# A change to a kernel

A Trainium2 kernel in raw Bass. Each change is traced through the code before it is run; then its result is given, and at the end why.

## The inputs

The reference program's inputs, by name, type and shape:

~~~text
x: float32 [8, 256, 256]
ctx_1024: float32 [8, 256, 256]
L0_attn_Wq: float32 [256, 256]
L0_attn_Wk: float32 [256, 256]
L0_attn_Wv: float32 [256, 256]
L0_attn_conv_q: float32 [256, 4]
L0_attn_conv_k: float32 [256, 4]
L0_attn_conv_v: float32 [256, 4]
L0_attn_Wb: float32 [256, 4]
L0_attn_fir_s: float32 [256, 3]
L0_attn_fir_m: float32 [256, 15]
L0_attn_fir_l: float32 [256, 64]
L0_attn_gW1: float32 [5376, 512]
L0_attn_gb1: float32 [512]
L0_attn_gW2: float32 [512, 20]
L0_attn_gb2: float32 [20]
L0_attn_log_tau: float32 [4]
L0_attn_eps_logit: float32 [4, 5]
L0_attn_norm_w: float32 [64]
L0_attn_Wo: float32 [256, 256]
L0_xattn_q_w: float32 [256, 256]
L0_xattn_q_b: float32 [256]
L0_xattn_k_w: float32 [256, 256]
L0_xattn_k_b: float32 [256]
L0_xattn_v_w: float32 [256, 256]
L0_xattn_v_b: float32 [256]
L0_xattn_o_w: float32 [256, 256]
L0_xattn_o_b: float32 [256]
L0_ffn_gate_w: float32 [256, 8]
L0_ffn_exp_gate: float32 [8, 256, 352]
L0_ffn_exp_up: float32 [8, 256, 352]
L0_ffn_exp_down: float32 [8, 352, 256]
L0_ffn_sh_gate: float32 [2, 256, 352]
L0_ffn_sh_up: float32 [2, 256, 352]
L0_ffn_sh_down: float32 [2, 352, 256]
~~~

## The kernel

This version passes the check below. Parts that the changes do not touch are left out, as marked.

~~~python
from collections import namedtuple
from contextlib import ExitStack
import concourse.bass as bass
from concourse import mybir
F32 = mybir.dt.float32
U32 = mybir.dt.uint32
I32 = mybir.dt.int32
F32R = mybir.dt.float32r
ALU = mybir.AluOpType
ACT = mybir.ActivationFunctionType
AX = mybir.AxisListType
P = 128
B, T, D = 8, 256, 256
# ... lines 14 to 18 left out
CH = 32
# ... lines 20 to 23 left out
NPATH = NF + 2
# ... lines 25 to 28 left out
XH, XD = 16, 16
XG = XH // NCH
NE, NSH, FF = 8, 2, 352
FT = [(0, 128), (128, 128), (256, 96)]
TG = 512
NTOK = B * T
STRIDE = NTOK + P
NB = 2 * NTOK // P + NE - 1
NROWS = 2 * NTOK + NB * P
XW = D + 4
C_ID, C_E0, C_W0, C_DW = D, D + 1, D + 2, D + 3
PAD_ID = 1.0e6
N_KEPT = 3 * NTOK // P * D + 5 * TT * D
STOP = object()
class Signal:
    def __init__(self, handle, base=0):
        self.handle, self.base, self.made = handle, base, 0
    def up(self, n=1):
        self.made += n
        return self.handle, n
# ... lines 49 to 51 left out
    def wait_ge(self, signal, n):
        value = signal.base + n
        if n > 0 and self.known.get(signal.handle.num, 0) < value:
            self.known[signal.handle.num] = value
            self.eng.wait_ge(signal.handle, value)
    def tick(self, signal):
        self.latest = signal, signal.made + 1
        return signal.up()
    def in_turn(self):
        if self.latest:
            self.wait_ge(*self.latest)
class Program:
    def __init__(self, nc, ctx):
        self.nc, self.ctx = nc, ctx
        self.pe, self.act, self.dve, self.pool, self.sp = (
            Eng(e) for e in (nc.tensor, nc.scalar, nc.vector, nc.gpsimd, nc.sync))
        self.free, self.count = [], 0
# ... lines 69 to 77 left out
    def signals(self, phase, names, pairs=""):
        made = [self.counter() for _ in names.split()] + [[self.counter(), self.counter()] for _ in pairs.split()]
        return namedtuple(phase, names.split() + pairs.split())(*made)
    def leave(self, signals):
        for s in signals:
            self.free += s if isinstance(s, list) else [s]
    def meet(self, landed):
        nc = self.nc
        for signal in landed:
            self.sp.wait_ge(signal, signal.made)
        for e in (nc.tensor, nc.scalar, nc.vector, nc.gpsimd, nc.sync):
            e.drain().then_inc(*self.met.up())
        self.meetings += 1
        for e in (self.pe, self.act, self.dve, self.pool, self.sp):
            e.wait_ge(self.met, 5 * self.meetings)
            e.latest = None
def interleave(parts):
    parts = list(parts)
    while parts:
        parts = [g for g in parts if next(g, STOP) is not STOP]
def weave(stages, n, before={}, beside={}):
    for s in range(n + len(stages) - 1):
        if s in before:
# ... lines 101 to 109 stand in the diff
def batch(dram, b):
    return dram.rearrange("b (t p) d -> p b t d", p=P)[:, b]
def flat(t):
    return t.rearrange("p a b -> p (a b)")
def heads(t):
    return t.rearrange("p t (h d) -> p t h d", h=H)
HS = [slice(0, DH), slice(DH, P)]
class Env:
    pass
def make_constants(pg, env):
    G, pool = pg.nc.gpsimd, pg.pool
    sb = env.sb
    s = pg.signals("Constants", "mask")
    env.constant = s.mask
    env.ident = sb("ident", [P, P])
    env.causal = sb("causal", [P, P])
    env.exponent = sb("exponent", [P, 2, 40])
    env.extra_row = sb("extra_row", [P, NCH])
# ... lines 128 to 130 left out
    G.affine_select(out=env.ident[:], in_=env.ident[:], compare_op=ALU.not_equal, fill=1.0, base=0, pattern=[[-1, P]],
                    channel_multiplier=1).then_inc(*pool.tick(s.mask))
# ... lines 133 to 135 left out
    G.affine_select(out=env.causal[:], in_=env.causal[:], compare_op=ALU.is_ge, fill=0.0, base=0, pattern=[[1, P]],
                    channel_multiplier=-1).then_inc(*pool.tick(s.mask))
# ... lines 138 to 143 left out
    G.affine_select(out=env.extra_row[:], in_=env.extra_row[:], compare_op=ALU.not_equal, fill=1.0, base=-XD,
                    pattern=[[-CH, NCH]], channel_multiplier=1).then_inc(*pool.tick(s.mask))
def place_counts(env):
    sb = env.sb
    env.expert_no = sb("expert_no", [P, NE])
# ... lines 149 to 155 stand in the diff
    env.counted = s.made
    pool.in_turn()
    G.memset(env.ones[:], 1.0).then_inc(*pool.tick(s.made))
    pool.in_turn()
    G.iota(env.row_no[:], [[P, TT]], base=0, channel_multiplier=1, allow_small_or_imprecise_dtypes=True).then_inc(*pool.tick(s.made))
    pool.in_turn()
    G.iota(env.block_no[:], [[1, NB]], base=0, channel_multiplier=0, allow_small_or_imprecise_dtypes=True).then_inc(*pool.tick(s.made))
    for e in range(NE):
        pool.in_turn()
        G.memset(env.expert_no[:, e:e + 1], float(e)).then_inc(*pool.tick(s.made))
# ... lines 166 to 173 left out
def views(room, at, size, pattern, count=1, **sizes):
    made = [room[:, at + i * size:at + (i + 1) * size].rearrange(pattern, **sizes) for i in range(count)]
    return made if count > 1 else made[0]
def phase_project_invert_and_fir(pg, a, env):
    nc, pe, act, dve, pool, sp = pg.nc, pg.pe, pg.act, pg.dve, pg.pool, pg.sp
    V, S, G = nc.vector, nc.scalar, nc.gpsimd
# ... lines 180 to 182 left out
    with ExitStack() as mem:
        def sb(n, shape, dt=F32):
            return mem.enter_context(nc.sbuf_tensor(n, shape, dt))
# ... lines 186 to 194 left out
        rows = views(room0, 0, n_rows, "p (n c) -> p n c", 2, n=NPATH)
# ... lines 196 to 200 left out
        xT = views(room1, n_raw + 2 * n_tok + 2 * n_x, n_x, "p (k t) -> p k t", k=KT)
# ... lines 202 to 224 left out
        for i, (lo, hi) in enumerate(((1.0 / DH, 1.0 / DH), (1.0 / DH, 1.0))):
            V.memset(sel[i][:], 0.0).then_inc(*s.sel_zero.up())
            dve.wait_ge(s.sel_zero, i + 1)
            for n in range(NPATH):
                r = n * ROW % CH
                V.memset(sel[i][0:DH, n, r:r + 1], lo).then_inc(*s.sel_made.up())
                V.memset(sel[i][DH:P, n, r + 1:r + 2], hi).then_inc(*s.sel_made.up())
        for e in (pe, act, dve):
            e.wait_ge(env.constant, env.constant.made)
        act.wait_ge(s.raw_zero, 1)
        def sp_weights():
            for w, src in zip((*W, wb), (a["Wq"], a["Wk"], a["Wv"], a["Wb"])):
                nc.sync.dma_start(w[:], src.rearrange("(k p) n -> p k n", p=P)).then_inc(*s.weights.up(16))
            for j, src in enumerate((a["conv_q"], a["conv_k"], a["conv_v"])):
                nc.sync.dma_start(taps[:, j], src.rearrange("(k p) i -> p k i", p=P)).then_inc(*s.weights.up(16))
            sp.wait_ge(s.wpad_zero, 1)
            for f, n_taps in enumerate(FIRS):
                nc.sync.dma_start(wpad[:, :, f, P - n_taps:P],
                                  a[f"fir{f}"].rearrange("(k p) i -> p k i", p=P)).then_inc(*s.wpad.up(16))
# ... lines 244 to 581 left out
        weave([idle, dve_project, dve_normalise], B, beside={last: dve_invert(0)})
# ... lines 583 to 586 left out
    env.sp_inverses, env.sp_late_hank, env.sp_stage, env.projected = sp_inverses, sp_late_hank, sp_stage, s
def sp_hank(pg, env, sl, at_a_time=HANK_DMAS):
# ... lines 589 to 603 left out
    env.params = env.top("params", [P, 3 * n_x + n_s])
    q, k, v = views(env.params, 0, n_x, "p (k n) -> p k n", 3, k=KT)
    env.Wx = {"q_w": q, "k_w": k, "v_w": v, "o_w": env.top("xo_w", [P, KT, D])}
    env.Ws = {"q_w": env.top("sq_w", [P, KT, XG, P]), "k_w": views(env.params, 3 * n_x, n_s, "p (k g n) -> p k g n", k=KT, g=XG)}
    env.gate_w = env.top("gate_w", [P, KT, NE])
    env.bq, env.bk = env.top("bq", [P, XG]), env.top("bk", [P, XG])
    env.bv, env.bo = env.top("bv", [P, D]), env.top("bo", [P, D])
def place_tokens_kept(nc, env):
    n_all, n_x, base = NTOK // P * D, TT * D, -(-nc.sbuf_base // 32) * 32
    env.kept = env.sb("kept", [P, N_KEPT])
    env.x2 = views(env.kept, 0, n_all, "p (n d) -> p n d", n=NTOK // P)
    turned = views(env.kept, n_all, n_all, "p (k t) -> p k t", 2, k=KT)
    env.x2T = [nc.alloc_sbuf_tensor_at(f"x2T{part}", [P, KT, NTOK], F32R, offset=base + 4 * n_all * i)
               for i, part in ((1, "hi"), (2, "lo"))]
    env.kS = lambda b, g: turned[g // KT][:, g % KT, b * T:(b + 1) * T]
    env.xin = views(env.kept, 3 * n_all, n_x, "p (t d) -> p t d", 4, t=TT)
    tables = 3 * n_all + 4 * n_x
    env.block_expert, env.spill = views(env.kept, tables, NB, "p n -> p n", 2)
    env.weight_no, env.first_row = (nc.alloc_sbuf_tensor_at(n, [1, NB], I32, offset=base + 4 * (tables + 96 + 48 * i))
                                    for i, n in enumerate(("weight_no", "first_row")))
# ... lines 624 to 634 left out
def pool_cross_parameters(pg, env, landed, made):
    G, pool = pg.nc.gpsimd, pg.pool
    pool.wait_ge(landed, CROSS_IN)
    for n, scale in (("q_w", float(XD) ** -0.5), ("k_w", 1.0)):
        for k in range(KT):
            pool.in_turn()
            G.tensor_scalar(env.Ws[n][:, k].rearrange("p g (s e) -> p (g s) e", s=NCH)[:, :, 0:XD],
                            env.Wx[n][:, k].rearrange("p (h d) -> p h d", h=XH), scale, 0.0, ALU.mult,
                            ALU.add).then_inc(*pool.tick(made))
    pool.in_turn()
    G.tensor_scalar(env.bq[:], env.bq[:], float(XD) ** -0.5, 0.0, ALU.mult, ALU.add).then_inc(*pool.tick(made))
    for c in range(NCH):
        pool.in_turn()
        G.tensor_scalar(env.bk[:], env.bk[:], env.extra_row[:, c:c + 1], 0.0, ALU.add, ALU.add).then_inc(*pool.tick(made))
def phase_delta_and_gate(pg, a, env):
    nc, pe, act, dve, pool, sp = pg.nc, pg.pe, pg.act, pg.dve, pg.pool, pg.sp
    V, S, G = nc.vector, nc.scalar, nc.gpsimd
# ... lines 652 to 657 left out
    fir_in, kv = [s.fir_in0, s.fir_in1, s.fir_in2], env.kv
    with ExitStack() as mem:
        def sb(n, shape, dt=F32):
            return mem.enter_context(nc.sbuf_tensor(n, shape, dt))
# ... lines 662 to 679 left out
        uT, u, oT = early("p (t c n) -> p t c n", n_x, 3, c=KT, t=TT)
        room = mem.enter_context(nc.sbuf_tensor("delta_room", [P, n_tok + 7 * n_x - 32], F32, side="right"))
# ... lines 682 to 688 left out
        xT = sb("dxT", [P, KT, T])
# ... lines 690 to 714 left out
        def pool_clear():
            pool.wait_ge(fir.fir_made, (RING + 1) * PAIRS)
            for t in g0:
                pool.in_turn()
# ... lines 719 to 728 stand in the diff
                G.memset(w[:].rearrange("p k g n -> p (k g n)"), 0.0).then_inc(*pool.tick(s.cleared))
            for w in (env.bq, env.bk):
                pool.in_turn()
                G.memset(w[:], 0.0).then_inc(*pool.tick(s.cleared))
# ... lines 733 to 756 left out
                nc.sync.dma_start(nw[HS[h], :], a["norm_w"].rearrange("(d o) -> d o", o=1)).then_inc(*s.gate_in.up(16))
            nc.sync.dma_start(gb2[:], a["gb2"].partition_broadcast(P)).then_inc(*s.gate_in.up(16))
            nc.sync.dma_start(lt[:], a["log_tau"].partition_broadcast(P)).then_inc(*s.gate_in.up(16))
            nc.sync.dma_start(flat(eps[:]), a["eps_logit"].rearrange("h n -> (h n)").partition_broadcast(P)).then_inc(*s.gate_in.up(16))
# ... lines 761 to 773 stand in the diff
            act.wait_ge(s.tau_log, 1)
            S.activation(t1[:], t1[:], ACT.Exp, scale=-1.0).then_inc(*s.tau_log.up())
            act.wait_ge(s.tau_log, 2)
            S.activation(t1[:], t1[:], ACT.Ln, bias=1.0).then_inc(*s.tau_log.up())
# ... lines 778 to 804 left out
        def sp_tokens(b):
# ... lines 806 to 812 left out
            sp.wait_ge(s.cleared, i + 1)
# ... lines 814 to 899 left out
        def act_invert(b):
# ... lines 901 to 1041 left out
        def act_states(b):
# ... lines 1043 to 1090 left out
        def act_statistics(b):
# ... lines 1092 to 1172 left out
        def act_gate(b):
# ... lines 1174 to 1200 left out
        def weighed(eng, i, n):
# ... lines 1202 to 1302 left out
        def act_project_out(b):
# ... lines 1304 to 1360 left out
        def sp_context(*batches):
            for b in batches:
                sp.wait_ge(s.s_made, B - 1)
                sp.wait_ge(s.vb, B - 1)
                sp.wait_ge(kv.c_turned, b - 1)
                nc.sync.dma_start(cin[b % 2][:], batch(a["ctx"], b)).then_inc(*kv.c_in[b % 2].up(16))
            yield
        def sp_x1():
            sp.wait_ge(s.path_turned, B)
            for b in range(4):
                sp.wait_ge(s.x1_out[b % 2], 16 * (b // 2 + 1))
                nc.sync.dma_start(env.xin[b][:], batch(env.x1_dram, b)).then_inc(*(kv.x_in0 + kv.x_in1)[b].up(16))
        def sp_last():
            sp_x1()
            yield from sp_context(6, 7)
        def pe_context(b):
            pe.wait_ge(kv.c_in[b % 2], 16 * (b // 2 + 1))
# ... lines 1378 to 1384 left out
            m.then_inc(*kv.c_turned.up())
        def pe_keys_values(b):
# ... lines 1387 to 1389 left out
            for half, name in enumerate((f"K{b}", f"k{b}")):
# ... lines 1391 to 1395 left out
                m.then_inc(*kv.k_made.up())
# ... lines 1397 to 1401 left out
            m.then_inc(*kv.v_made.up())
        def act_context(b):
            act.wait_ge(s.path_turned, B)
            act.wait_ge(kv.c_turned, b + 1)
            act.wait_ge(kv.v_made, b - 1)
            S.copy(flat(cT[b % 2][:]), kv_bank(f"c{b}")).then_inc(*kv_copied(f"c{b}").up())
        def act_keys(b):
            act.wait_ge(s.cross_made, CROSS_MADE)
            for half, name in enumerate((f"K{b}", f"k{b}")):
                act.wait_ge(kv.k_made, 2 * b + half + 1)
# ... lines 1412 to 1415 left out
        def dve_values(b):
            dve.wait_ge(kv.v_made, b + 1)
            V.tensor_tensor(env.x2[:, b * TT:(b + 1) * TT, :], kv_bank(f"v{b}").rearrange("p (t d) -> p t d", t=TT),
                            env.bv[:].unsqueeze(1).broadcast_to([P, TT, D]), ALU.add).then_inc(*kv_copied(f"v{b}").up())
        def rounds(of):
# ... lines 1421 to 1424 left out
        C, K = pe_context, pe_keys_values
        pe_beside = {10: rounds({0: ((C, 0), (C, 1)), 1: ((K, 0),), 2: ((C, 2),), 4: ((K, 1), (C, 3)), 5: ((K, 2), (C, 4))}),
                     11: rounds({0: ((K, 3),), 2: ((C, 5),), 3: ((K, 4), (C, 6)), 4: ((K, 5), (C, 7)), 5: ((K, 6), (K, 7))})}
        C, K = act_context, act_keys
        act_beside = {10: rounds({0: ((C, 0), (C, 1)), 1: ((K, 0),), 2: ((C, 2),), 4: ((K, 1), (C, 3)), 5: ((K, 2), (C, 4))}),
                      11: rounds({0: ((K, 3),), 2: ((C, 5),), 3: ((K, 4), (C, 6)), 4: ((K, 5), (C, 7)), 5: ((K, 6), (K, 7))})}
        v = dve_values
        dve_beside = {10: rounds({2: ((v, 0),), 8: ((v, 1),), 11: ((v, 2),)}),
                      11: rounds({2: ((v, 3),), 4: ((v, 4),), 5: ((v, 5),), 12: ((v, 6), (v, 7))})}
        sp_beside = {9: sp_context(0, 1), 10: sp_context(2, 3, 4), 11: sp_last()}
        sp_first()
# ... lines 1436 to 1442 stand in the diff
              {6: lambda: pool_cross_parameters(pg, env, s.cross_in, s.cross_made)})
        pg.meet([env.fir_out, s.cross_in, *s.x1_out])
# ... lines 1445 to 1450 stand in the diff
    env.w = [sb(f"w{part}", [P, 2, KT, FF], F32R) for part in ("hi", "lo")]
    env.wd = [sb(f"wd{part}", [P, len(FT), D], F32R) for part in ("hi", "lo")]
def all_of(t):
    return t.rearrange("p j k n -> p (j k n)")
def sp_shared_weights(pg, a, env, e):
    nc, sp, s = pg.nc, pg.sp, env.weights
    sp.wait_ge(s.lo, 3 * e)
# ... lines 1458 to 1462 left out
def act_shared_weights(pg, env, e):
    nc, act, s = pg.nc, pg.act, env.weights
    act.wait_ge(s.up_in, 32 * (e + 1))
    nc.scalar.copy(all_of(env.w[0][:]), all_of(env.raw[:])).then_inc(*s.hi.up())
    act.wait_ge(s.down_in, 32 * (e + 1))
    nc.scalar.copy(env.wd[0][:, 0:2], env.rawd[:, 0:2]).then_inc(*s.hi.up())
    nc.scalar.copy(env.wd[0][0:FF - 2 * P, 2], env.rawd[0:FF - 2 * P, 2]).then_inc(*s.hi.up())
def pool_shared_weights(pg, env, e):
    G, pool, s = pg.nc.gpsimd, pg.pool, env.weights
    raw, rawd, (w_hi, w_lo), (d_hi, d_lo) = env.raw, env.rawd, env.w, env.wd
    pool.wait_ge(s.hi, 3 * e + 1)
    pool.in_turn()
    G.tensor_tensor(all_of(w_lo[:]), all_of(raw[:]), all_of(w_hi[:]), ALU.subtract).then_inc(*pool.tick(s.lo))
    pool.wait_ge(s.hi, 3 * e + 2)
    pool.in_turn()
    G.tensor_tensor(d_lo[:, 0:2], rawd[:, 0:2], d_hi[:, 0:2], ALU.subtract).then_inc(*pool.tick(s.lo))
    pool.wait_ge(s.hi, 3 * e + 3)
    f = FF - 2 * P
    pool.in_turn()
    G.tensor_tensor(d_lo[0:f, 2], rawd[0:f, 2], d_hi[0:f, 2], ALU.subtract).then_inc(*pool.tick(s.lo))
def place_cross_room(nc, env):
    n_hT, n_down, base = len(FT) * TG, NE * D, -(-nc.sbuf_base // 32) * 32
    env.cross_room = room = env.sb("cross_room", [P, 2 * NCH * TT * T + 3 * XG * T + 2 * TT * XH * CH + TT * XG * P + KT * T])
    *env.sg, h0, h1 = views(room, 0, TG, "p n -> p n", 4)
    env.h = [h0, h1]
    env.hT = [[nc.alloc_sbuf_tensor_at(f"hT{part}{i}", [P, len(FT), TG], F32R, offset=base + 4 * (4 * TG + (2 * i + k) * n_hT))
               for k, part in enumerate(("hi", "lo"))] for i in range(2)]
    spare = 4 * TG + 4 * n_hT
    env.wdr = [views(r, at, n_down, "p (e n) -> p e n", e=NE) for r, at in
               ((env.params, 0), (room, spare), (env.kept, 3 * NTOK // P * D))]
    env.tables = room[:, spare + n_down:]
def phase_cross(pg, a, env):
# ... lines 1495 to 1501 stand in the diff
    x_in, shared = [*env.kv.x_in0, *env.kv.x_in1], [*s.shared0, s.shared1[0]]
    with ExitStack() as mem:
        def sb(n, shape, dt=F32):
            return mem.enter_context(nc.sbuf_tensor(n, shape, dt))
# ... lines 1506 to 1513 left out
        vv = views(room, at, TT * XH * CH, "p (t h d) -> p t h d", 2, t=TT, h=XH)
        at += 2 * TT * XH * CH
        mx = views(room, at, TT * XG * P, "p (t g n) -> p t g n", t=TT, g=XG)
        xT = views(room, at + TT * XG * P, KT * T, "p (k t) -> p k t", k=KT)
        oTs = [sb(f"coT{i}", [P, XG, T]) for i in range(2)]
        rs = sb("rs", [P, TT, XH])
# ... lines 1520 to 1523 left out
        lgT = env.params[0:NE, NE * D:NE * D + T]
        lg = sb("clg", [P, TT, NE])
# ... lines 1526 to 1529 left out
        oh = sb("c_oh", [P, TT, 2, NE])
        chosen, rank = views(env.params, NE * D + T + P, TT * NE, "p (t e) -> p t e", 2, t=TT)
        slot_f = sb("c_slot_f", [P, TT, 2])
        slot = [sb(f"c_slot{i}", [P, TT, 2], U32) for i in range(2)]
        V.memset(mx[:], 0.0).then_inc(*s.cleared.up())
        V.tensor_tensor(env.strict, env.causal[:], ident[:], ALU.subtract).then_inc(*s.cleared.up())
# ... lines 1536 to 1541 stand in the diff
            pool.in_turn()
            G.memset(vv[i][:], 1.0).then_inc(*pool.tick(s.vv_ones))
        ORDER = (("o0", 3), ("xT", 0), ("mx1", 2), ("o1", 3), ("rk", 4), ("onT", 3), ("q0", 0), ("y", 3), ("q1", 0), ("mx0", 1), ("yT", 3),
                 ("lgT", 3), ("lg", 3))
        turn = {}
        for step in range(B + 4):
            for name, stage in ORDER:
                if 0 <= step - stage < B:
                    turn[name, step - stage] = len(turn)
# ... lines 1551 to 1570 left out
        def pe_queries(b):
# ... lines 1572 to 1574 left out
            pe_turned(bank("xT", b), xin[b % 4]).then_inc(*s.x_turned.up())
            yield
            for half in range(2):
# ... lines 1578 to 1584 left out
                m.then_inc(*s.q_made.up())
                yield
        def act_queries(b):
            yield
            act.wait_ge(s.x_turned, b + 1)
            act.wait_ge(s.q_made, 2 * b)
            S.copy(flat(xT[:]), bank("xT", b)).then_inc(*out_of("xT", b).up())
            yield
        def dve_queries(b):
            yield
            yield
            dve.wait_ge(s.p2_made, XG * (b - 2))
            for half in range(2):
                yield
                dve.wait_ge(s.q_made, 2 * b + half + 1)
# ... lines 1600 to 1604 left out
        def pool_values(b):
            pool.wait_ge(s.pv_made, XG * (b - 1))
            pool.in_turn()
            G.tensor_copy(vv[b % 2][:, :, :, 0:XD].rearrange("p t h d -> p (t h) d"),
                          env.x2[:, b * TT:(b + 1) * TT, :].rearrange("p t (h d) -> p (t h) d", h=XH)).then_inc(*pool.tick(s.vv))
# ... lines 1610 to 1612 left out
        def pe_maxes(b):
            for slot in range(2 * XG):
                if slot % 2:
                    g = slot // 2
                    copied(pe, f"q{g // 2}", b)
                    if b >= 1:
                        pe.wait_ge(s.ex, XG * (b - 1) + g + 1)
                    else:
                        pe.wait_ge(s.mx, g)
# ... lines 1622 to 1625 left out
                    m.then_inc(*s.p1_made.up())
# ... lines 1627 to 1629 left out
        def pe_mx(b, half):
            pe.wait_ge(s.mx, XG * b + 2 * half + 2)
# ... lines 1632 to 1635 left out
            m.then_inc(*s.mx_turned.up())
        def dve_maxes(b):
            for slot in range(2 * XG):
                if slot % 2:
                    g = slot // 2
                    dve.wait_ge(s.p1_made, XG * b + g + 1)
                    dve.wait_ge(s.mx_turned, 2 * (b - 1) + g // 2 + 1)
                    V.tensor_reduce(mx[:, :, g, XD:P:CH].rearrange("p t c -> p c t"),
                                    ps[:, 0:NCH, :].rearrange("p c (t k) -> p c t k", t=TT), AX.X, ALU.max,
                                    negate=True).then_inc(*s.mx.up())
# ... lines 1646 to 1648 left out
        def dve_mx(b, half):
            dve.wait_ge(s.mx_turned, 2 * b + half + 1)
# ... lines 1651 to 1760 left out
        def dve_output(b):
            i = b % 2
            for t in range(TT):
                dve.wait_ge(s.oT_turned, 2 * b + t + 1)
                src = head_pairs(bank(f"o{t}", b))
                V.reciprocal(rs[:, t, :], src[:, :, XD]).then_inc(*s.rs.up())
                dve.wait_ge(s.rs, 2 * b + t + 1)
                dve.wait_ge(s.o_turned, b)
# ... lines 1769 to 1776 left out
            dve.wait_ge(rows_out[i], 64 * (b // 2))
# ... lines 1778 to 1780 left out
            V.tensor_tensor(yd, yd, bo[:].unsqueeze(1).broadcast_to([P, TT, D]), ALU.add).then_inc(*s.biased.up())
# ... lines 1782 to 1796 left out
            V.tensor_copy(lg[:], bank("lg", b)[:, 0:TT * NE].rearrange("p (t n) -> p t n", t=TT)).then_inc(*out_of("lg", b).up())
# ... lines 1798 to 1806 left out
            V.tensor_scalar(y[i][:, :, C_ID], env.row_no[:], float(b * T), None, ALU.add).then_inc(*s.route.up())
# ... lines 1808 to 1818 left out
        def pool_output(b):
# ... lines 1820 to 1836 left out
            G.tensor_tensor(env.x2T[1][:, :, b * T:(b + 1) * T], onT[:], env.x2T[0][:, :, b * T:(b + 1) * T],
                            ALU.subtract).then_inc(*pool.tick(s.lo))
# ... lines 1839 to 1848 left out
        def dve_place(b):
            i, k = b % 2, 7 * b
            filled = env.filled
            V.tensor_tensor(oh[:], tif[:, :, 0:2].unsqueeze(3).broadcast_to([P, TT, 2, NE]),
                            env.expert_no[:].unsqueeze(1).unsqueeze(1).broadcast_to([P, TT, 2, NE]), ALU.is_equal).then_inc(*s.place.up())
# ... lines 1854 to 1864 left out
            V.tensor_tensor(oh[:], oh[:], rank.unsqueeze(2).broadcast_to([P, TT, 2, NE]), ALU.mult).then_inc(*s.place.up())
# ... lines 1866 to 1868 left out
            V.tensor_copy(slot[i][:], slot_f[:]).then_inc(*s.place.up())
            copied(dve, "rk", b)
            yield
        def pool_place(b):
# ... lines 1873 to 1879 stand in the diff
                for j in range(2):
# ... lines 1881 to 1886 stand in the diff
        def sp_routed_down(k):
            f0, fn = FT[k]
            nc.sync.dma_start(env.wdr[k][0:fn], a["exp_down"][:, f0:f0 + fn].rearrange("e p n -> p e n")).then_inc(*experts.routed_in.up(16))
        def sp_last():
# ... lines 1891 to 1896 stand in the diff
            sp_routed_down(2)
        experts = env.experts
        firsts = Shared(pg, env, experts, 0)
        def free(eng):
            eng.wait_ge(s.pv_made, XG * B)
            eng.wait_ge(s.ex, XG * B)
            eng.wait_ge(s.oT, 2 * B)
        def tokens(eng, tg):
# ... lines 1905 to 1934 stand in the diff
    def take(size, pattern="p n -> p n", **sizes):
        at[0] += size
        return views(env.tables, at[0] - size, size, pattern, **sizes)
    count, limit, blocks, ended = take(NE), take(n_t), take(NE), take(NE)
    first_f, least = take(NB), take(NB)
    last = at[0]
    past = take(NB * NE, "p (b e) -> p b e", e=NE)
    at[0] = last
    over, upto = take(NE * n_t, "p (e n) -> p e n", e=NE), take(NE * NE, "p (e f) -> p e f", e=NE)
    def table():
        full, no = env.filled[:, 0], env.expert_no
# ... lines 1946 to 1972 stand in the diff
def before(q):
    return q - (1, 3, 2)[q % NFT]
def units():
    for tg in range(NG_X + 1):
# ... lines 1977 to 1980 left out
class Shared:
    def __init__(self, pg, env, s, e):
        self.pg, self.env, self.s, self.e = pg, env, s, e
# ... lines 1984 to 1990 left out
    def pe(self, tokens=None):
        nc, pe, env, s, e = self.pg.nc, self.pg.pe, self.env, self.s, self.e
        ps, w, wd, sw = env.ps, env.w, env.wd, env.weights
        for up, down in units():
            if up:
                tg, n, f0, fn, par, q = self.unit(up)
                pe.wait_ge(sw.lo, 3 * e + 1)
                if tokens:
                    tokens(pe, tg)
                for j in (0, 1):
                    if before(q) >= 0:
                        pe.wait_ge((s.silu, s.h)[j], before(q) + 1)
# ... lines 2003 to 2008 left out
            if down:
                tg, half, d, bank, others = self.result(down)
                pe.wait_ge(s.lo, (e * NG_X + tg + 1) * NFT)
                pe.wait_ge(sw.lo, 3 * e + 3)
                pe.wait_ge(s.acc, 2 * (d - others) + 2)
# ... lines 2014 to 2021 left out
    def act(self):
        S, act, env, s, e = self.pg.nc.scalar, self.pg.act, self.env, self.s, self.e
        for up, down in units():
            if up:
                tg, n, f0, fn, par, q = self.unit(up)
                act.wait_ge(s.up_made, 2 * q + 1)
                if before(q) >= 0:
                    act.wait_ge(s.h, before(q) + 1)
                S.activation(env.sg[par][0:fn, :], env.ps[0:fn, 2 * par, :], ACT.Silu).then_inc(*s.silu.up())
                act.wait_ge(s.h, q + 1)
                act.wait_ge(s.down_made, 2 * (e * NG_X + tg - 1))
                S.copy(env.hT[tg % 2][0][0:fn, n, :], env.h[par][0:fn, :]).then_inc(*s.hi.up())
            yield
    def dve(self, tokens=None, finish=None):
        V, dve, env, s, e = self.pg.nc.vector, self.pg.dve, self.env, self.s, self.e
        finishing = []
        for up, down in units():
            if up:
                tg, n, f0, fn, par, q = self.unit(up)
                dve.wait_ge(s.up_made, 2 * q + 2)
                dve.wait_ge(s.silu, q + 1)
                if before(q) >= 0:
                    dve.wait_ge(s.lo, before(q) + 1)
                V.tensor_tensor(env.h[par][0:fn, :], env.sg[par][0:fn, :], env.ps[0:fn, 2 * par + 1, :], ALU.mult).then_inc(*s.h.up())
            if down:
# ... lines 2047 to 2052 left out
                for k in range(2):
                    dst = env.x2[:, tg * (TG // P) + half * 2 + k, :]
                    V.tensor_tensor(dst, env.ps[:, bank, k * D:(k + 1) * D], dst, ALU.add).then_inc(*s.acc.up())
# ... lines 2056 to 2064 left out
    def pool(self, at=None):
        G, pool, env, s = self.pg.nc.gpsimd, self.pg.pool, self.env, self.s
        for k, (up, down) in enumerate(units()):
            if up:
                tg, n, f0, fn, par, q = self.unit(up)
                pool.wait_ge(s.hi, q + 1)
                pool.in_turn()
                G.tensor_tensor(env.hT[tg % 2][1][0:fn, n, :], env.h[par][0:fn, :], env.hT[tg % 2][0][0:fn, n, :],
                                ALU.subtract).then_inc(*pool.tick(s.lo))
            if at:
                at(k, down)
            yield
def all_units(program):
    for _ in program:
        pass
def phase_experts(pg, a, env):
    nc, pe, act, dve, pool, sp = pg.nc, pg.pe, pg.act, pg.dve, pg.pool, pg.sp
    V, S, G = nc.vector, nc.scalar, nc.gpsimd
    s, y_out = env.experts, [pg.unused() for _ in range(4)]
    ps, ident, acc, wr, wdr = env.ps, env.ident, env.x2, env.wr, env.wdr
    out = a["out"].rearrange("b (t p) d -> p (b t) d", p=P)
    with ExitStack() as inner:
        def sb(n, shape, dt=F32):
            return inner.enter_context(nc.sbuf_tensor(n, shape, dt))
        xb = [sb(f"xb{i}", [P, XW]) for i in range(4)]
        xbT = [sb(f"xbT{i}", [P, KT, P]) for i in range(2)]
        bsg, hb = [t[:, 0:FF] for t in env.sg], [t[:, 0:FF] for t in env.h]
        hbT = [sb(f"hbT{i}", [P, NFT, P]) for i in range(2)]
        yb = [sb(f"yb{i}", [P, D]) for i in range(4)]
        NI = 8
# ... lines 2095 to 2101 stand in the diff
                    sp_shared_weights(pg, a, env, 1)
                sp.wait_ge(s.xT_made, j - 3)
                sp.wait_ge(s.info, 4 * (j - 3))
                row = nc.sync.value_load(env.first_row[0:1, j:j + 1], min_val=0, max_val=NE * STRIDE)
                nc.sync.dma_start(xb[j % 4][:], env.xs_dram[bass.ds(row, P)]).then_inc(*x_in[j % 4].up(16))
        def pe_turn_rows(j):
            pe.wait_ge(x_in[j % 4], 16 * (j // 4 + 1))
            pe.wait_ge(s.xT, j)
# ... lines 2110 to 2112 left out
        def pe_up(j, e):
            pe.wait_ge(s.xT, j + 1)
            for half in range(2):
                pe.wait_ge((s.block_silu, s.block_h)[half], j - 1)
# ... lines 2117 to 2120 left out
        def pe_turn_hidden(j):
            pe.wait_ge(s.block_h, j + 1)
            pe.wait_ge(s.hT, j)
            for n, (f0, fn) in enumerate(FT):
                m = nc.tensor.transpose(ps[0:fn, 4, n * P:(n + 1) * P], hb[j % 2][:, f0:f0 + fn], ident[:])
            m.then_inc(*s.hT_made.up())
        def pe_down(j, e):
            pe.wait_ge(s.hT, j + 1)
            pe.wait_ge(s.weighed, j - 1)
# ... lines 2130 to 2133 left out
        def pe_blocks():
            experts = {}
# ... lines 2136 to 2146 left out
        def act_rows(j):
            act.wait_ge(s.xT_made, j + 1)
            act.wait_ge(s.gu_made, 2 * (j - 1))
            S.copy(flat(xbT[j % 2][:]), ps[:, 7, 0:D]).then_inc(*s.xT.up())
        def act_blocks():
            act_rows(0)
            for j in range(NB + 1):
                if j < NB:
                    act.wait_ge(s.gu_made, 2 * j + 1)
                    act.wait_ge(s.block_h, j - 1)
                    S.activation(bsg[j % 2], ps[:, 2 * (j % 2), 0:FF], ACT.Silu).then_inc(*s.block_silu.up())
                if j >= 1:
                    act.wait_ge(s.hT_made, j)
                    act.wait_ge(s.dn_made, j - 2)
                    S.copy(flat(hbT[(j - 1) % 2][:]), ps[:, 4, 0:NFT * P]).then_inc(*s.hT.up())
# ... lines 2162 to 2165 left out
        def dve_info(j):
# ... lines 2167 to 2175 left out
            V.tensor_tensor(dest_row[:, c], dest[:, c], env.spill[:, j:j + 1], ALU.min).then_inc(*s.info.up())
        def dve_blocks():
            for j in range(NB + 2):
                if j < NB:
                    dve_info(j)
                    dve.wait_ge(s.gu_made, 2 * j + 2)
                    dve.wait_ge(s.block_silu, j + 1)
                    dve.wait_ge(s.hT_made, j - 1)
                    V.tensor_tensor(hb[j % 2], bsg[j % 2], ps[:, 2 * (j % 2) + 1, 0:FF], ALU.mult).then_inc(*s.block_h.up())
                if j >= 2:
# ... lines 2186 to 2188 left out
                    dve.wait_ge(y_out[n % 4], 16 * (n // 4))
                    V.tensor_scalar(yb[n % 4][:], ps[:, 5 + n % 2, 0:D], weight[:, n % NI:n % NI + 1], None,
                                    ALU.mult).then_inc(*s.weighed.up())
        def pool_blocks():
            for j in range(NB):
                if j == 8:
                    pool_shared_weights(pg, env, 1)
                pool.wait_ge(s.info, 4 * j + 4)
                pool.wait_ge(s.weighed, j + 1)
                G.indirect_dma_start(env.y2_dram, bass.IndirectOffsetOnAxis(ap=dest_row[:, j % NI:j % NI + 1], axis=0), yb[j % 4][:],
                                     None).then_inc(*y_out[j % 4].up(16))
        sp_blocks()
        pe_blocks()
# ... lines 2202 to 2215 stand in the diff
                for k in range(2):
                    rows = env.y2_dram[k * NTOK + n * T:k * NTOK + (n + 1) * T]
                    nc.sync.dma_start(yr[n % 4][:, k], rows.rearrange("(t p) d -> p t d", p=P)).then_inc(*y_in[n % 4].up(16))
            for n in range(B):
                sp.wait_ge(s.applied, 2 * n + 2)
                nc.sync.dma_start(out[:, n * TT:(n + 1) * TT, :], acc[:, n * TT:(n + 1) * TT, :]).then_inc(*s.out.up(16))
        def dve_finish(n):
            y, bn, mv = acc[:, n * TT:(n + 1) * TT, :], bns[n % 2], mvs[n % 2]
            dve.wait_ge(s.acc, 2 * (2 * NG_X + n) + 2)
# ... lines 2225 to 2261 left out
def decoder_program(nc, a, plan):
    with ExitStack() as ctx:
        pg = Program(nc, ctx)
        env = Env()
        env.sb = lambda n, shape, dt=F32: ctx.enter_context(nc.sbuf_tensor(n, shape, dt))
        env.ps = ctx.enter_context(nc.psum_tensor("ps", [P, 8, 512], F32))
        env.tok_dram = nc.dram_tensor("tok_dram", [B, P, TT * 3 * D], F32).ap()
        env.a_dram = nc.dram_tensor("a_dram", [B, NP, NCH, CH, CH], F32).ap()
        env.t_dram = nc.dram_tensor("t_dram", [2, NG, P, CH, CH], F32).ap()
        env.fir_dram = nc.dram_tensor("fir_dram", [NF, D // CH, NTOK, CH], F32).ap()
        env.w1s_dram = nc.dram_tensor("w1s_dram", [NS * NPATH * H, HF], F32).ap()
        env.x1_dram = nc.dram_tensor("x1_dram", [B, T, D], F32).ap()
        env.beta = env.sb("beta", [P, B, NP])
        env.rt_dram = nc.dram_tensor("rt_dram", [SLICES, NF, P + BLK, SL], F32).ap()
        env.fir_out, env.hank_zero, env.hank_in = pg.counter(), pg.counter(), [pg.counter() for _ in range(RING)]
# ... lines 2277 to 2280 left out
        env.top = lambda n, shape, dt=F32: ctx.enter_context(nc.sbuf_tensor(n, shape, dt, side="right"))
        env.xs_dram = nc.dram_tensor("xs_dram", [NE * STRIDE + P, XW], F32).ap()
        place_cross_parameters(env)
        env.done = ("wpad_zero", "wpad", "sel_zero", "sel_made", "filters_turned", "filters_copied", "xT_turned", "xT_copied",
                    "beta_made", "tanh", "first", "mac", "silu")
# ... lines 2286 to 2292 stand in the diff
        env.weights = pg.signals("Weights", "hi lo up_in down_in")
        env.experts = pg.signals(
            "Experts", "routed_in table up_made silu h hi lo down_made acc xT_made xT gu_made block_silu block_h hT_made hT "
            "dn_made info weighed added bn rstd applied out", "x_in0 x_in1 y_in0 y_in1")
        place_shared_weights(env, env.sb)
        env.wr = env.sb("wr", [P, NE, KT, 2, FF])
        place_cross_room(nc, env)
        phase_cross(pg, a, env)
        pg.leave(env.kv)
# ... lines 2302 to 2309 left out
def kernel(**inputs):
# ... lines 2311 to 2320 left out
    _, plan = build({})
# ... lines 2322 to 2325 left out
~~~

## The check

Each version is built for the chip and then run in the instruction-level simulator with its race detector on. The run must end, and the outputs must be finite and agree with the reference within bounds. A version can fail by a data race, a semaphore race, a deadlock, NaN or inf, wrong values, a read of memory that it has not written, or a refusal by the build. The simulator fills memory that was never written with NaN and refuses most reads of bytes that still belong to an earlier tile.

## Change 1, to the kernel above

~~~diff
--- before.py
+++ after.py
@@ -101,9 +101,10 @@
             before[s]()
         parts = [stage(s - k) for k, stage in enumerate(stages) if 0 <= s - k < n]
         interleave(parts + [beside[s]] if s in beside else parts)
-def some(pieces, n):
-    for _ in range(n):
-        next(pieces, STOP)
+def in_rounds(pieces, rounds):
+    for r in range(max(rounds) + 1):
+        if r in rounds:
+            next(pieces, STOP)
         yield
 def idle(b):
     yield
@@ -149,7 +150,6 @@
     env.row_no = sb("row_no", [P, TT])
     env.block_no = sb("block_no", [P, NB])
     env.ones = sb("ones", [P, P])
-    env.blank = sb("blank", [P, XW])
 def make_counts(pg, env):
     G, pool = pg.nc.gpsimd, pg.pool
     s = pg.signals("Counts", "made")
@@ -719,10 +719,6 @@
                 G.memset(flat(t[:]), 0.0).then_inc(*pool.tick(s.cleared))
             pool.wait_ge(fir.fir_made, SLICES * PAIRS)
             pool.in_turn()
-            G.memset(env.blank[:], 0.0).then_inc(*pool.tick(kv.blank))
-            pool.in_turn()
-            G.memset(env.blank[:, C_ID:C_ID + 1], PAD_ID).then_inc(*pool.tick(kv.blank))
-            pool.in_turn()
             G.memset(flat(sbd[:]), 0.0).then_inc(*pool.tick(s.cleared))
             for w in env.Ws.values():
                 pool.in_turn()
@@ -761,13 +757,6 @@
         def sp_cross():
             sp.wait_ge(s.cleared, 7)
             load_cross_parameters(pg, a, env, s.cross_in)
-        def act_blank():
-            act.wait_ge(kv.blank, 2)
-            places = env.xs_dram.rearrange("(p n) w -> p n w", p=P)
-            for k in range(4):
-                q = slice(k * CH, (k + 1) * CH)
-                nc.scalar.dma_start(places[q], env.blank[q].unsqueeze(1).broadcast_to([CH, (NE * STRIDE + P) // P, XW])).then_inc(
-                    *kv.blank_out.up(16))
         def act_parameters():
             act.wait_ge(s.gate_in, GATE_IN)
             S.activation(t1[:], lt[:], ACT.Abs).then_inc(*s.tau_log.up())
@@ -1436,7 +1425,7 @@
         weave([sp_invert, sp_states, sp_statistics, sp_gate, sp_project_out], B, {3: sp_cross, 11: lambda: interleave([sp_context(5)])},
               sp_beside)
         weave([pe_invert, pe_states, idle, pe_gate, pe_project_out], B, {3: pe_await}, pe_beside)
-        weave([act_invert, act_states, act_statistics, act_gate, act_project_out], B, {2: act_parameters, 8: act_blank}, act_beside)
+        weave([act_invert, act_states, act_statistics, act_gate, act_project_out], B, {2: act_parameters}, act_beside)
         weave([dve_invert, dve_states, dve_statistics, dve_gate, dve_project_out], B, {2: dve_parameters, 3: dve_await}, dve_beside)
         pool_clear()
         weave([idle, idle, pool_statistics, pool_gate, pool_project_out], B,
@@ -1445,6 +1434,7 @@
     pg.leave(s)
     pg.leave([x for name, x in env.projected._asdict().items() if name not in env.done])
     pg.leave([env.fir_out, env.hank_zero, *env.hank_in])
+BLANKS = 4
 PARTS = ((0, 0), (0, 1), (1, 0))
 def place_shared_weights(env, sb):
     env.raw, env.rawd = sb("w_raw", [P, 2, KT, FF]), sb("wd_raw", [P, len(FT), D])
@@ -1495,7 +1485,7 @@
     nc, pe, act, dve, pool, sp = pg.nc, pg.pe, pg.act, pg.dve, pg.pool, pg.sp
     V, S, G = nc.vector, nc.scalar, nc.gpsimd
     s = pg.signals(
-        "Cross", "cleared vv_ones vv x_turned q_made p1_made mx mx_turned p2_made ex pv_made oT oT_turned rs o_turned "
+        "Cross", "cleared blank blank_out vv_ones vv x_turned q_made p1_made mx mx_turned p2_made ex pv_made oT oT_turned rs o_turned "
         "y_made biased bn rstd applied kept y_turned hi lo lg_made lg_turned route ex2 place rk_made",
         "shared0 shared1")
     rows_out = [pg.unused(), pg.unused()]
@@ -1536,6 +1526,11 @@
         for e in range(NE):
             V.memset(env.filled[:, 0, e:e + 1], float(e * STRIDE)).then_inc(*s.cleared.up())
         dve.wait_ge(s.cleared, 2 + NE)
+        blank = views(env.params, 0, BLANKS * XW, "p (n w) -> p n w", n=BLANKS)
+        pool.in_turn()
+        G.memset(blank, 0.0).then_inc(*pool.tick(s.blank))
+        pool.in_turn()
+        G.memset(blank[:, :, C_ID:C_ID + 1], PAD_ID).then_inc(*pool.tick(s.blank))
         make_counts(pg, env)
         dve.wait_ge(env.counted, env.counted.made)
         for i in range(2):
@@ -1873,7 +1868,7 @@
             i = b % 2
             for _ in range(4):
                 yield
-            pool.wait_ge(env.kv.blank_out, 64)
+            pool.wait_ge(s.blank_out, s.blank_out.made)
             pool.wait_ge(s.route, 11 * b + 11)
             pool.wait_ge(s.place, 7 * b + 7)
             for t in range(TT):
@@ -1881,6 +1876,12 @@
                     G.indirect_dma_start(env.xs_dram, bass.IndirectOffsetOnAxis(ap=slot[i][:, t, j:j + 1], axis=0), y[i][:, t, :],
                                          None).then_inc(*rows_out[i].up(16))
             yield
+        def sp_blank():
+            sp.wait_ge(s.blank, 2)
+            places, times = env.xs_dram[0:NE * STRIDE].rearrange("(p k n) w -> p k n w", p=P, n=BLANKS), NE * STRIDE // P // BLANKS
+            for k in range(0, times, 2):
+                nc.sync.dma_start(places[:, k:k + 2], blank.unsqueeze(1).broadcast_to([P, 2, BLANKS, XW])).then_inc(*s.blank_out.up(16))
+            nc.sync.dma_start(env.xs_dram[NE * STRIDE:NE * STRIDE + P], blank[:, 0]).then_inc(*s.blank_out.up(16))
         def sp_routed_up(e):
             for j, n in enumerate(("exp_gate", "exp_up")):
                 nc.sync.dma_start(env.wr[:, e, :, j], a[n][e].rearrange("(k p) n -> p k n", p=P)).then_inc(*experts.routed_in.up(16))
@@ -1891,6 +1892,7 @@
             sp.wait_ge(s.pv_made, XG * B)
             sp.wait_ge(s.ex, XG * B)
             sp.wait_ge(s.mx_turned, 2 * B)
+            sp.wait_ge(s.blank_out, s.blank_out.made)
             sp_routed_down(0)
             sp_routed_down(1)
             copied(sp, "y", B - 1)
@@ -1905,30 +1907,30 @@
             eng.wait_ge(s.kept, 2 * (tg + 1))
             eng.wait_ge(s.lo, 2 * (tg + 1))
         def beside(units, tables=None):
-            return {B + 2: some(units, B + 2), B + 3: units if tables is None else both(units, tables)}
+            return {B + 2: in_rounds(units, (1, 2, 3, 4, 6, 8)), B + 3: units if tables is None else both(units, tables)}
         def both(units, tables):
             for n, _ in enumerate(units):
-                if n >= 2:
+                if n != 1 and n != 2:
                     next(tables, STOP)
                 yield
             for _ in tables:
                 pass
         dve_table = place_tokens(pg, env, experts)
         def sp_weights(e):
-            if e == 0:
+            if e == 1:
                 sp_shared_weights(pg, a, env, 0)
             sp_routed_up(e)
-        sp_before = {e + 1: lambda e=e: sp_weights(e) for e in range(NE)} | {B + 2: sp_last}
+        SHARED = 5
+        sp_before = {0: sp_blank} | {e + 2: lambda e=e: sp_weights(e) for e in range(NE)} | {B + 2: sp_last}
         weave([sp_queries, idle, idle, idle, idle], B, sp_before)
         weave([pe_queries, pe_maxes, pe_attend, pe_output, pe_place], B, {B + 2: lambda: free(pe)}, beside(firsts.pe(tokens)))
         weave([act_queries, idle, act_attend, act_output, idle], B,
-              {1: lambda: act_shared_weights(pg, env, 0), B + 2: lambda: free(act)}, beside(firsts.act()))
+              {SHARED: lambda: act_shared_weights(pg, env, 0), B + 2: lambda: free(act)}, beside(firsts.act()))
         weave([dve_queries, dve_maxes, dve_attend, dve_output, dve_place], B, {B + 2: lambda: free(dve)},
               beside(firsts.dve(tokens), dve_table()))
         weave([idle, pool_values, idle, pool_output, pool_place], B,
-              {1: lambda: pool_shared_weights(pg, env, 0), B + 2: lambda: free(pool)}, beside(firsts.pool()))
-        pg.meet([*rows_out, experts.routed_in])
-    pg.leave(s)
+              {SHARED + 1: lambda: pool_shared_weights(pg, env, 0), B + 2: lambda: free(pool)}, beside(firsts.pool()))
+    env.rows_out = rows_out
 def place_tokens(pg, env, s):
     V, dve = pg.nc.vector, pg.dve
     n_t, at = NTOK // P, [0]
@@ -1946,27 +1948,27 @@
         def step(made):
             made.then_inc(*s.table.up())
             dve.wait_ge(s.table, s.table.made)
+        step(V.tensor_scalar(limit, env.block_no[:, 0:n_t], float(P), None, ALU.mult))
+        step(V.tensor_tensor(upto, no[:].unsqueeze(2).broadcast_to([P, NE, NE]), no[:].unsqueeze(1).broadcast_to([P, NE, NE]), ALU.is_ge))
+        step(V.tensor_scalar(env.spill, env.block_no[:], float(P), float(2 * NTOK), ALU.mult, ALU.add))
+        step(V.tensor_tensor(env.spill, env.spill, env.row_no[:, 0:1].broadcast_to([P, NB]), ALU.add))
+        yield
         step(V.scalar_tensor_tensor(out=count, in0=no[:], scalar=-float(STRIDE), in1=full, op0=ALU.mult, op1=ALU.add))
-        step(V.tensor_scalar(limit, env.block_no[:, 0:n_t], float(P), None, ALU.mult))
         step(V.tensor_tensor(over, count.unsqueeze(2).broadcast_to([P, NE, n_t]), limit.unsqueeze(1).broadcast_to([P, NE, n_t]), ALU.is_gt))
         step(V.tensor_reduce(blocks, over, AX.X, ALU.add))
-        step(V.tensor_tensor(upto, no[:].unsqueeze(2).broadcast_to([P, NE, NE]), no[:].unsqueeze(1).broadcast_to([P, NE, NE]), ALU.is_ge))
         step(V.tensor_tensor(upto, upto, blocks.unsqueeze(1).broadcast_to([P, NE, NE]), ALU.mult))
-        yield
         step(V.tensor_reduce(ended, upto, AX.X, ALU.add))
         step(V.tensor_tensor(past, env.block_no[:].unsqueeze(2).broadcast_to([P, NB, NE]), ended.unsqueeze(1).broadcast_to([P, NB, NE]),
                              ALU.is_ge))
         step(V.tensor_reduce(env.block_expert, past, AX.X, ALU.add))
         step(V.tensor_scalar(env.weight_no[:], env.block_expert[0:1], float(NE - 1), None, ALU.min))
+        yield
         step(V.tensor_tensor(past, past, blocks.unsqueeze(1).broadcast_to([P, NB, NE]), ALU.mult))
         step(V.tensor_reduce(least, past, AX.X, ALU.add))
-        yield
         step(V.tensor_tensor(least, env.block_no[:], least, ALU.subtract))
         step(V.tensor_scalar(least, least, float(P), None, ALU.mult))
         step(V.scalar_tensor_tensor(out=first_f, in0=env.block_expert, scalar=float(STRIDE), in1=least, op0=ALU.mult, op1=ALU.add))
         step(V.tensor_scalar(env.first_row[:], first_f[0:1], float(NE * STRIDE), None, ALU.min))
-        step(V.tensor_scalar(env.spill, env.block_no[:], float(P), float(2 * NTOK), ALU.mult, ALU.add))
-        step(V.tensor_tensor(env.spill, env.spill, env.row_no[:, 0:1].broadcast_to([P, NB]), ALU.add))
         yield
     return table
 NG_X, NFT = NTOK // TG, len(FT)
@@ -2095,7 +2097,17 @@
         other, dest, weight = (sb(n, [P, NI]) for n in ("other", "dest", "weight"))
         dest_row = sb("dest_row", [P, NI], U32)
         x_in = [*s.x_in0, *s.x_in1]
-        pg.meet([])
+        units_up = (NTOK // TG) * len(FT)
+        for rows in env.rows_out:
+            sp.wait_ge(rows, rows.made)
+        sp.wait_ge(s.table, s.table.made)
+        pe.wait_ge(s.table, s.table.made)
+        pe.wait_ge(s.routed_in, s.routed_in.made)
+        pe.wait_ge(s.silu, units_up)
+        pe.wait_ge(s.h, units_up)
+        pe.wait_ge(s.acc, 2 * (NTOK // TG) * 2)
+        act.wait_ge(s.h, units_up)
+        dve.wait_ge(s.lo, units_up)
         def sp_blocks():
             for j in range(NB):
                 if j == 2:
@@ -2202,14 +2214,21 @@
         act_blocks()
         dve_blocks()
         pool_blocks()
-        pg.meet(y_out)
     with ExitStack() as inner:
         def sb(n, shape, dt=F32):
             return inner.enter_context(nc.sbuf_tensor(n, shape, dt))
         yr = [sb(f"yr{i}", [P, 2, TT, D]) for i in range(4)]
         bns, mvs = [sb(f"ebn{i}", [P, TT, 6]) for i in range(2)], [sb(f"emv{i}", [P, TT, 2]) for i in range(2)]
         y_in = [*s.y_in0, *s.y_in1]
-        pg.meet([])
+        pe.wait_ge(s.block_silu, NB)
+        pe.wait_ge(s.block_h, NB)
+        pe.wait_ge(s.hT, NB)
+        pe.wait_ge(s.xT, NB)
+        pe.wait_ge(s.weighed, NB)
+        act.wait_ge(s.block_h, NB)
+        dve.wait_ge(s.hT_made, NB)
+        for rows in y_out:
+            sp.wait_ge(rows, rows.made)
         def sp_results():
             for n in range(B):
                 sp.wait_ge(s.added, 2 * (n - 3))
@@ -2286,7 +2305,7 @@
         pg.leave([x for name, x in env.projected._asdict().items() if name in env.done])
         place_tokens_kept(nc, env)
         place_counts(env)
-        env.kv = pg.signals("KeysValues", "c_turned k_made v_made blank blank_out", "c_in copied0 copied1 x_in0 x_in1")
+        env.kv = pg.signals("KeysValues", "c_turned k_made v_made", "c_in copied0 copied1 x_in0 x_in1")
         phase_delta_and_gate(pg, a, env)
         env.strict, env.filled = env.params[:, NE * D + T:NE * D + T + P], env.sb("filled", [P, TT, NE])
         env.y2_dram = nc.dram_tensor("y2_dram", [NROWS, D], F32).ap()
~~~

### Trace

1. Hunks in order:
- `some` becomes `in_rounds`, which advances its generator only in the named rounds.
- `env.blank` goes. Its two memsets on `kv.blank`, `act_blank` and the step-8 call go too.
- Cross signals gain `blank` and `blank_out`, and `BLANKS = 4`.
- Cross builds `blank` in `env.params` from column 0. `sp_blank` fills `xs_dram`. `pool_place` and `sp_last` wait on `s.blank_out`.
- Shared-unit rounds, table order, weight-load steps and `SHARED` move.
- The meeting after the cross phase and `pg.leave(s)` go.
- Three meetings in `phase_experts` become named waits.
- `env.kv` loses two names.

2. Does `blank` overwrite live bytes? Its size is 4*260 = 1040 columns. `env.params` holds q, k, v at 0..1536 (n_x = 512) and the spread k weights at 1536..2560. The cross weights there are read by `pool_cross_parameters` and by the key and value work of the delta phase, all before `pg.meet([env.fir_out, s.cross_in, *s.x1_out])`. In the cross phase `lgT` starts at 2048, `strict` at 2304 and `chosen` at 2432. The one later tenant of 0..1040 is `wdr[0]`, at 0..2048. `sp_last` waits `s.blank_out` at its full count before `sp_routed_down(0)`. That overlap closes.

3. Coverage: STRIDE = 2176, so NE*STRIDE = 17408, 136 rows per partition and `times` = 34. k runs 0, 2, ..., 32, which gives 17 DMAs of [128, 2, 4, 260]. The last covers k = 32, 33. One more writes rows 17408..17535 from `blank[:, 0]`. All 17536 rows are filled, the same as the removed 137 per partition. The source has a zero-step dimension, and a source may repeat. Its last two dimensions are contiguous (1040 elements), and the destination run is 2080 contiguous elements, so the shapes match.

4. Semaphore: 18*16 = 288. The SP weave is emitted first, so `s.blank_out.made` in `pool_place` and in `sp_last` reads 288 and not 0. Several DMAs share it, but each waiter asks for the total, and the Trainium skill's DMA page says a full count means that all data has landed. The memsets are chained by `pool.in_turn()`, and SP waits `s.blank` at 2.

5. Removed pool memsets: the `pool.in_turn()` before `G.memset(flat(sbd[:]), 0.0)` stays, and neither removed memset ticked `s.cleared`, so `sp.wait_ge(s.cleared, 7)` keeps its meaning.

6. Weight loads: SP issues the routed loads at steps 2..9 and the shared load at step 3. ACT copies at step 5 after `up_in` 32 and `down_in` 32. Pool subtracts at step 6 after `hi` 1, 2, 3. The PE units wait for `sw.lo` in step 10. ACT's wait points to SP step 3, and Pool's to ACT step 5. Nothing points forward, so no cycle appears here.

7. `in_rounds(units, (1, 2, 3, 4, 6, 8))`: six units instead of ten run in step 10. Can this deadlock? Every engine uses the same rounds. PE unit q needs `silu` and `h` of `before(q)`, at most q-1, from an earlier round. So the parts it depends on are no later than with one unit per round. Units 6 onward start in step 11. tg = 3 begins at unit 9, after output(7) has been emitted. The bank chosen by `result(down)` is left out; the units only move later relative to the cross work.

8. Table order: `over` lies at table columns 118..246, `upto` at 246..310 and `past` at 118..430. `upto` is now written first, before `over`, and these two are disjoint. `past` is written only after `ended` has consumed `upto`. `count` reads `env.filled`, which dve_place(7) updates. The old trigger was n = 2, the new one is n = 3, so it comes no earlier. At n = 0 only `limit`, `upto` and `spill` are written. Table columns are room columns 10240..10752, the cross `xT`. PE's last read of it is covered by DVE's `q_made` waits. `spill` sits at kept column 14375, past `xin` and `wdr[2]` (12288..14336). The last trigger is n = 4, and `first_row` is written there.

9. Entering the experts without a meeting. `xb` and the other inner tensors reuse cross addresses. SP waits both `rows_out` totals and `s.table`. The rows were issued after `route` 88 and `place` 56, and `place` needs the rank matmuls, which follow the lg chain from PE and ACT. Pool's last read of `onT` could still be running when the rows are issued. Its units in step 11 call `pool.in_turn()` before `pool_place(7)` reaches its DMAs after four yields, so that tick has been awaited. The op behind `kept` is left out.

10. `xbT`, `hbT`, `yb`: ACT writes after `xT_made` or `hT_made`, and DVE writes `yb` after the down matmuls. Those depend on `x_in`, hence on SP's waits. The body of `dve_info` is left out.

11. `bsg` aliases `env.sg`, and ACT waits `s.h` 12 (4*3). `hb` aliases `env.h`, whose readers are ACT and Pool. DVE waits `lo` 12, and `lo` follows `hi`. PE banks 0..3 are covered by `silu` 12 and `h` 12, and the down banks by `acc` 16 (4 groups, 2 halves, 2 pieces). DVE's cross reads of batch 7 precede the last `acc`. PE waits `routed_in` at 16*(16+3) = 304 and `table` before reading weights or indices.

12. Shared weights e = 1: SP overwrites `raw` after weights `lo` 3, which follows `hi` 3, so both readers are done. ACT's overwrite of `w_hi` sits in lines left out. An ACT instruction placed after a `gu_made` wait would be behind the first shared matmuls, since matmuls complete in program order.

13. Leaving the blocks. PE waits `block_silu`, `block_h`, `hT`, `xT` and `weighed` at 39, which frees banks 0..3, 4, 7 and 5, 6. ACT waits `block_h` 39 before rewriting `sg`, and DVE waits `hT_made` 39 before rewriting `h`. For hT at tg = 0, ACT asks `down_made` 6, past the last reader of that buffer. `yr` reuses `xb`, `hbT` and `yb`: SP waits every `y_out`, which implies `weighed` and hence the down matmuls. `y_out` is evaluated after `pool_blocks()`, so its totals are real.

14. Are semaphores reused with nothing in between? `pg.leave(s)` is gone, so the cross ones are not recycled. `pg.leave(env.kv)` stays, and the only later allocation printed is `pg.unused()`, whose body is left out. The kv and Cross changes cancel (-2, +2).

15. Weighing: no fault follows from the printed lines. The riskiest new access is the SP write of `xb` over cross buffers without a meeting. The `rows_out` and `s.table` waits close it as far as the printed lines show. The remaining doubt lies in omitted readers and in the body of `unused`. The forecast is a pass.

Verdict before the run: it passes the check (chance of passing: 80 in 100).

### Result

The version passed the check. It also gave the right result on a Trainium2 chip.

## Why change 1 passed

A near version failed with a data race:

~~~text
RaceCondition: Single-core race (core 0)
WRITE(wr) without proper synchronization with prior op WRITE(wr) that updates sem2 to 252, but this WRITE only waited on sem2 >= 172. Both are SDMA packets (numbered per (queue, engine) ring, over the whole run, in the order their producers registered them): prior is packets on HWDGE queue of SP (qSPDynamicHW) engines 0,1,2,3,4,5,6,7,8,9,10,11,12,13,14,15 (#394 on engine 0); current is packets on HWDGE queue of SP (qSPDynamicHW) engines 0,1,2,3,4,5,6,7,8,9,10,11,12,13,14,15 (#396 on engine 0): same ring (engine 0), but no packet from #394 up to (not including) #396 carries DMB or WB, and a bit [cut]
[cut]
~~~

From that version to this one:

~~~diff
--- before.py
+++ after.py
@@ -1918,9 +1918,9 @@
         dve_table = place_tokens(pg, env, experts)
         def sp_weights(e):
-            if e == 2:
+            if e == 1:
                 sp_shared_weights(pg, a, env, 0)
             sp_routed_up(e)
         SHARED = 5
-        sp_before = {0: sp_blank} | {e + 2: lambda e=e: sp_weights(e) for e in range(NE)} | {B + 2: lambda: (sp_weights(NE - 1), sp_last())}
+        sp_before = {0: sp_blank} | {e + 2: lambda e=e: sp_weights(e) for e in range(NE)} | {B + 2: sp_last}
         weave([sp_queries, idle, idle, idle, idle], B, sp_before)
         weave([pe_queries, pe_maxes, pe_attend, pe_output, pe_place], B, {B + 2: lambda: free(pe)}, beside(firsts.pe(tokens)))
~~~

The easiest place to break is the moved loading of the expert weights. `sp_weights(e)` calls `sp_routed_up(e)`, which sends two SP DMAs into `env.wr[:, e, :, j]` and waits for nothing before them. It is safe while every slice is written once. Here `{e + 2: lambda e=e: sp_weights(e) for e in range(NE)}` gives steps 2 to 9, one expert each, and step B + 2 = 10 holds only `sp_last`.

The near version kept those entries but put `(sp_weights(NE - 1), sp_last())` at step 10. Expert 7 was therefore loaded at step 9 and again at step 10. The message reports WRITE(wr) against a prior WRITE(wr) on the same SP ring, with a wait of only 172 against 252. It names no expert; the twice-loaded slices of expert 7 are the likely pair. The deciding rule is stated by the message and by the Trainium skill's DMA page: two DMAs on one queue that write the same bytes are not ordered in completion, so on SP's queue only a completion semaphore orders them. The other edit, `e == 2` to `e == 1`, only moves the shared load from step 4 to step 3.

Both near-version loads copy the same source, so damage on a chip is doubtful; not run. In this version readers are covered by `pe.wait_ge(s.routed_in, s.routed_in.made)`.

The trace in hindsight. The forecast was right. Step 6 places the routed loads at steps 2 to 9, and step 11 recounts `routed_in` as 16*(16+3) = 304, which holds only if every expert is loaded once. Neither step asks whether two unordered DMAs could write one `wr` slice, so the risk that broke the near version is closed only by implication. Steps 9, 10, 12 and 14 left doubts on omitted lines (the op behind `kept`, `dve_info`, the later overwrite of `w_hi`, the body of `unused`). The passing run shows that the checker found no race there.

To carry over. When loads are moved between entries of a step schedule, list every entry with its expert and check that no destination slice is written by two DMAs without a completion wait between them, even on one queue.
